# A change to a kernel

A Trainium2 kernel in raw Bass. Each change is traced through the code before it is run; then its result is given, and at the end why.

## The inputs

From the reference program:

~~~python
kernel_name = 'mk_gnn_ffn_d4_gnn_r64_d198d8'
~~~

The reference program's inputs, by name, type and shape:

~~~text
x: float32 [128, 768]
src: int32 [4224]
dst: int32 [4224]
edge_weight: float32 [4224]
L0_gnn_W1: float32 [768, 6144]
L0_gnn_a_src1: float32 [8, 768]
L0_gnn_a_dst1: float32 [8, 768]
L0_gnn_b1: float32 [6144]
L0_gnn_W2: float32 [6144, 768]
L0_gnn_a_src2: float32 [1, 768]
L0_gnn_a_dst2: float32 [1, 768]
L0_gnn_b2: float32 [768]
L0_ffn_v_w: float32 [768]
L0_ffn_v_b: float32 []
L0_ffn_gate_w: float32 [768, 8]
L0_ffn_gate_b: float32 [8]
L0_ffn_w1: float32 [8, 768, 48]
L0_ffn_b1: float32 [8, 48]
L0_ffn_w2: float32 [8, 48, 768]
L0_ffn_b2: float32 [8, 768]
L0_ffn_out_w: float32 [2, 768]
L0_ffn_out_b: float32 [768]
L0_ffn_bk_scale: float32 [768]
L1_gnn_W: float32 [768, 768]
L1_gnn_b: float32 [768]
L1_ffn_Wg: float32 [768, 4]
L1_ffn_bg: float32 [4]
L1_ffn_Wge: float32 [4, 768, 8]
L1_ffn_bge: float32 [4, 8]
L1_ffn_W1: float32 [32, 768, 48]
L1_ffn_b1: float32 [32, 48]
L1_ffn_W2: float32 [32, 48, 768]
L1_ffn_b2: float32 [32, 768]
L2_gnn_Wd: float32 [768, 24]
L2_gnn_bd: float32 [24]
L2_gnn_Wu: float32 [24, 768]
L2_gnn_bu: float32 [768]
L2_gnn_W1: float32 [768, 256]
L2_gnn_b1: float32 [256]
L2_gnn_W2: float32 [256, 768]
L2_gnn_b2: float32 [768]
L2_ffn_w_in: float32 [64, 768]
L2_ffn_g_in: float32 [768]
L2_ffn_w_out: float32 [768, 32]
L2_ffn_g_out: float32 [32]
L3_gnn_W1: float32 [768, 768]
L3_gnn_b1: float32 [768]
L3_gnn_W2: float32 [768, 768]
L3_gnn_b2: float32 [768]
L3_ffn_wq: float32 [768, 768]
L3_ffn_bq: float32 [768]
L3_ffn_wk: float32 [768, 768]
L3_ffn_bk: float32 [768]
L3_ffn_wv: float32 [768, 768]
L3_ffn_bv: float32 [768]
L3_ffn_wo: float32 [768, 768]
L3_ffn_bo: float32 [768]
L3_ffn_ln1_g: float32 [768]
L3_ffn_ln1_b: float32 [768]
L3_ffn_ln2_g: float32 [768]
L3_ffn_ln2_b: float32 [768]
L3_ffn_fc1_w: float32 [48, 768]
L3_ffn_fc1_b: float32 [48]
L3_ffn_fc2_w: float32 [768, 48]
L3_ffn_fc2_b: float32 [768]
L3_ffn_r_ln_g: float32 [768]
L3_ffn_r_ln_b: float32 [768]
L3_ffn_r_in_w: float32 [512, 768]
L3_ffn_r_in_b: float32 [512]
L3_ffn_r_o1_w: float32 [512, 1024]
L3_ffn_r_o1_b: float32 [512]
L3_ffn_r_o2_w: float32 [256, 512]
L3_ffn_r_o2_b: float32 [256]
L3_ffn_r_o3_w: float32 [4, 256]
L3_ffn_r_o3_b: float32 [4]
L3_ffn_lra_down: float32 [3, 256, 768]
L3_ffn_lra_up: float32 [3, 768, 256]
~~~

## The kernel

This version passes the check below. Parts that the changes do not touch are left out, as marked.

~~~python
import concourse.bass as bass
from concourse import mybir
from contextlib import ExitStack
F32 = mybir.dt.float32
BF16 = mybir.dt.bfloat16
I32 = mybir.dt.int32
ALU = mybir.AluOpType
ACT = mybir.ActivationFunctionType
AX = mybir.AxisListType
P = 128
D = 768
C = D // P
# ... lines 13 to 15 left out
EC = EDGES // P
HEADS1 = 8
WIN = 512
# ... lines 19 to 31 left out
BIT = 32
RHD = 512
AH, AD = 12, 64
MLP = 48
HALVES = ((0, WIN), (WIN, D))
EVEN = D // 2
POSITION = [0, 4, 1, 5, 2, 6, 3, 7, 8, 10, 9, 11]
# ... lines 39 to 75 left out
def build(nc, a, out):
    ctx = ExitStack()
    with ctx:
        def sb(name, shape, dt=F32):
            return ctx.enter_context(nc.sbuf_tensor(name, shape, dt))
        def sem(name):
            return ctx.enter_context(nc.semaphore(name))
# ... lines 83 to 86 left out
        xT = sb("xT", [P, C, P])
# ... lines 88 to 90 left out
        g4 = sb("g4", [P, D])
        h1 = sb("h1", [P, 2 * D])
        h2 = sb("h2", [P, 2 * D])
        avec = sb("avec", [P, 2 * D])
# ... lines 95 to 130 left out
        ps = ctx.enter_context(nc.psum_tensor("ps", [P, 8 * WIN], F32))
        def bank(n, w=WIN, off=0, rows_=P):
            return ps[0:rows_, n * WIN + off:n * WIN + off + w]
        def head_psum(par):
            return ps[:, 0:D] if par == 0 else ps[:, WIN + 256:WIN + 256 + D]
        def score_ps(at):
            return ps[:, at * P:(at + 1) * P] if at < 10 else ps[:, (at + 2) * P:(at + 3) * P]
        def hat_at(c):
            return bank(4 + c // 2, P, c % 2 * P) if c < 5 else bank(7, P)
        ident = shiftm[:, P:2 * P]
# ... lines 141 to 146 left out
        state = h2[:, 384:416]
        prod = h2[:, 512:672]
        w_in_q = g2[:, 256:448].bitcast(BF16)
        w_out_q = g3[0:BIT, 256:640].bitcast(BF16)
        bits = h2[:, 0:384].bitcast(BF16)
        bitsT = h2[:, 384:768].bitcast(BF16)
        SMALL = 16 * 7
        S = {}
        def s(name):
            if name not in S:
                S[name] = sem(name)
            return S[name]
# ... lines 159 to 166 left out
        for u, parts in enumerate(UNITS):
# ... lines 168 to 193 left out
        fc2T = h1[:, 0:C * (MLP + 1)]
        lower, upper = slice(0, MLP + 1), slice(64, 64 + MLP + 1)
        woT, wo_mid = h1[:, 512:512 + C * BIT], h1[0:2 * BIT, D:D + EVEN]
        y_two = g1[:, 2 * P:2 * P + 2 * BIT]
        def even(at, n):
            return bank(at + n, EVEN)
# ... lines 200 to 221 left out
        def _(sp):
            def load_avec(h):
                wait(sp, "alpha_ready", h)
                sp.dma_start(avec[:], a["gat_a"][bass.ds(h, 1), :].broadcast_to([P, 2 * D])).then_inc(S["avec_in"], 16)
# ... lines 226 to 271 left out
            for n, (lo, hi) in enumerate(HALVES):
# ... lines 273 to 276 left out
        def _(pool):
            def link(ins):
                chained(pool, "pool_step", ins)
            def inverse_root(k, root=rstd[:], of=var[:], half=mhalf):
                pool.wait_ge(s("var_ready"), k)
                pool.tensor_tensor(root, of, half, ALU.pow).then_inc(s("rstd_ready"), 1)
# ... lines 283 to 290 left out
            pool.tensor_copy(identb[:], ident).then_inc(s("constants"), 1)
# ... lines 292 to 342 left out
            load_row(avec[:], "l1_b1", 2 * D)
# ... lines 344 to 348 left out
            pool.dma_start(g4[0:BIT, :], a["l2_wout"]).then_inc(s("in_wout"), 16)
# ... lines 350 to 356 left out
            load_row(avec[:, 0:D], "l3_b1")
            load_row(avec[:, D:2 * D], "bv")
# ... lines 359 to 368 left out
            load_row(avec[:, 0:D], "bo")
            inverse_root(11)
        @block.scalar
        def _(act):
            def copy(dst, src):
                return nc.scalar.activation(dst, src, ACT.Copy)
            def link(ins):
                chained(act, "act_step", ins)
            def part_T(k):
                for n in (0, 2):
                    act.wait_ge(s("T_ps"), 3 * k - 2 + n)
                    copy(xT[:, 2 * n:2 * n + 2, :], bank(4 + n, 2 * P).rearrange("p (c n) -> p c n", n=P)) \
# ... lines 381 to 388 left out
            def head_rows(h, par):
# ... lines 390 to 393 left out
                copy(h1[:, par * D:(par + 1) * D], head_psum(par)).then_inc(S["h_rows"], 1)
# ... lines 395 to 398 left out
            def head_attnT(h, par):
                wait(act, "attnT_ps", h + 1)
                copy(attnT[:, par, :], bank(7, P, 384)).then_inc(S["attnT_ready"], 1)
# ... lines 402 to 410 left out
            for n, name in enumerate(("dst", "src")):
# ... lines 412 to 431 left out
            copy(h1[:, 0:WIN], bank(4)).then_inc(s("gat2_rows"), 1)
# ... lines 433 to 438 left out
            nc.scalar.activation(h1[:, 0:H0], h1[:, 0:H0], ACT.Gelu_apprx_tanh).then_inc(s("gelu0"), 1)
            act.wait_ge(s("hid0_ps"), 1)
            copy(h1[:, H0:2 * H0], ps[:, 4 * WIN:4 * WIN + H0]).then_inc(s("hid0T"), 1)
            act.wait_ge(s("l2_ps"), 1)
            copy(wuT, bank(6, C * (DOWN + 1))).then_inc(s("l2_copied"), 1)
            act.wait_ge(s("l2_ps"), 2)
            copy(up_first, bank(1, HID2, 0, DOWN + 1)).then_inc(s("l2_copied"), 1)
# ... lines 446 to 451 left out
            def hidden_gelu(g):
                act.wait_ge(s("hid1_ready"), g + 1)
                nc.scalar.activation(h1[:, g * H0:(g + 1) * H0], h1[:, g * H0:(g + 1) * H0], ACT.Gelu) \
                    .then_inc(s("gelu1"), 1)
            def hidden_T(g):
                act.wait_ge(s("hid1_ps"), g + 1)
                copy(h2[:, g * H0:(g + 1) * H0], bank(4 + g % 2, H0)).then_inc(s("hid1T"), 1)
# ... lines 459 to 467 left out
            copy(woT, bank(7, C * BIT)).then_inc(s("early_copied"), 1)
# ... lines 469 to 474 left out
            for t in range(4):
                last = copy(h1[t // 2 * BIT:(t // 2 + 1) * BIT, D + t % 2 * D // 4:D + (t % 2 + 1) * D // 4],
                            ps[t * BIT:(t + 1) * BIT, 3 * WIN:3 * WIN + D // 4])
            last.then_inc(s("early_copied"), 1)
            act.wait_ge(s("l2_ps"), 6)
            copy(g3[:, 0:HID2], bank(2, HID2)).then_inc(s("l2_copied"), 1)
# ... lines 481 to 485 left out
            for n, signal in enumerate(("T_outer_ready", "T_inner_ready", "T_outer_ready")):
                act.wait_ge(s("T_ps"), 16 + n)
                nc.scalar.activation(xT[:, 2 * n:2 * n + 2, :], bank(4 + n, 2 * P).rearrange("p (c n) -> p c n", n=P),
                                     ACT.Copy, scale=-1.0).then_inc(s(signal), 1)
            act.wait_ge(s("mlp_ps"), 1)
            copy(fold_row, bank(7, MLP, 0, 2)).then_inc(s("mlp_copied"), 1)
            act.wait_ge(s("bits_ps"), 1)
            copy(bitsT[:, 0:D // 2], bank(4, D // 4).bitcast(BF16)).then_inc(s("bitsT_ready"), 1)
            act.wait_ge(s("gated"), 1)
            nc.scalar.activation(g1[:, 2 * BIT:3 * BIT], g1[:, BIT:2 * BIT], ACT.Exp, scale=-1.0).then_inc(s("gate_exp"), 1)
            act.wait_ge(s("bits_ps"), 4)
            copy(zT[0:2 * BIT, :], bank(6, P, 2 * P, 2 * BIT)).then_inc(s("early_copied"), 1)
            for n in range(2):
                act.wait_ge(s("early_ps"), 4 + n)
                copy(g1[:, n * EVEN:(n + 1) * EVEN], even(2, n)).then_inc(s("early_copied"), 1)
            act.wait_ge(s("early_ps"), 7)
            nc.scalar.activation(xn[:, EVEN:D], even(2, 1), ACT.Relu).then_inc(s("early_copied"), 1)
            part_T(7)
            act.wait_ge(s("mlp_ps"), 2)
            copy(fold_rows, bank(7, 2 * MLP, 2 * P)).then_inc(s("mlp_copied"), 1)
            for c in range(C):
                nc.scalar.activation(fc1w[:, c, :], fc1w[:, c, :], ACT.Copy, scale=col("ln2_g", c))
            act.wait_ge(s("mlp_ps"), 3)
            copy(fc2T, bank(7, C * (MLP + 1))).then_inc(s("mlp_copied"), 1)
            nc.scalar.activation(cell("scrap"), mhalf[:], ACT.Gelu)
            act.wait_ge(s("xb_ready"), 4)
            act.wait_ge(s("mlp_ps"), 4)
            for part in (lower, upper):
                copy(row1[part, 0:EVEN], ps[part, 2 * WIN:2 * WIN + EVEN]).then_inc(s("mlp_copied"), 1)
            affine_T("zhatT_ps", xT[:].rearrange("p c n -> p (c n)"), "r_ln", "xrT")
            affine_T("zhatT_ps", g1, "ln1", "xaT")
            for f in range(4):
                act.wait_ge(s("rin_ps"), f + 1)
                nc.scalar.activation(h1[:, f * P:(f + 1) * P], bank(f % 2, P), ACT.Gelu, bias=col("r_in_b", f)) \
                    .then_inc(s("eT_ready"), 1)
            for f in range(4):
                act.wait_ge(s("ro1_ps"), f + 1)
                nc.scalar.activation(h1[:, 512 + f * P:512 + (f + 1) * P], bank(6 + f % 2, P), ACT.Gelu,
                                     bias=col("r_o1_b", f)).then_inc(s("h1T_ready"), 1)
            for f in range(2):
                act.wait_ge(s("ro2_ps"), f + 1)
                nc.scalar.activation(h1[:, 1024 + f * P:1024 + (f + 1) * P], bank(f % 2, P), ACT.Gelu,
                                     bias=col("r_o2_b", f)).then_inc(s("h2T_ready"), 1)
            for h in range(AH):
                if h % 4 == 0:
                    act.wait_ge(s("smax"), h // 4 + 1)
                if h == 0:
                    act.wait_ge(s("ro3_ps"), 1)
                nc.scalar.activation(h1[:, h * P:(h + 1) * P], score_ps(h), ACT.Exp,
                                     bias=cell("s_negmax", AH)[:, h:h + 1], scale=AD ** -0.5,
                                     accum_out=cell("s_sum", AH)[:, h:h + 1]).then_inc(s("sexp"), 1)
# ... lines 537 to 546 stand in the diff
                copy(xT[:, 2 * n:2 * n + 2, :], bank((6, 7, 4)[n], 2 * P).rearrange("p (c n) -> p c n", n=P)) \
                    .then_inc(s("T_outer_ready"), 1)
            act.wait_ge(s("mlp_rows"), 1)
            nc.scalar.activation(fold_rows[:, 0:MLP], fold_rows[:, MLP:2 * MLP], ACT.Gelu).then_inc(s("mlp_copied"), 1)
            act.wait_ge(s("mlp_ps"), 6)
            copy(zT[:], bank(5, P, 2 * P)).then_inc(s("mlp_copied"), 1)
            part_T(9)
        @block.vector
        def _(dve):
            def link(ins):
                chained(dve, "dve_step", ins)
            def statistics(n, src):
                lo, hi = HALVES[n]
                nc.vector.bn_stats(stats[:, n, :], src[:, lo:hi]).then_inc(S["dve_step"], 1)
                used["dve_step"] += 1
                if n == 1:
                    dve.wait_ge(S["dve_step"], used["dve_step"])
            def whiten(k):
                link(nc.vector.bn_aggr(mv[:], stats[:].rearrange("p a b -> p (a b)")))
                nc.vector.tensor_scalar(var[:], mv[:, 1:2], LN_EPS, None, ALU.add).then_inc(s("var_ready"), 1)
                dve.wait_ge(s("rstd_ready"), k)
            def normalise(k, dst, src, signal):
                whiten(k)
                for lo, hi in ((0, D // 2), (D // 2, D)):
                    nc.vector.tensor_scalar(dst[:, lo:hi], src[:, lo:hi], mv[:, 0:1], rstd[:], ALU.subtract, ALU.mult) \
                        .then_inc(s(signal), 1)
            def centre(k):
                link(nc.vector.bn_aggr(mv[:], stats[:].rearrange("p a b -> p (a b)")))
                nc.vector.tensor_scalar(var[:], mv[:, 1:2], LN_EPS, None, ALU.add).then_inc(s("var_ready"), 1)
                for lo, hi in ((0, D // 2), (D // 2, D)):
                    nc.vector.tensor_scalar(xn[:, lo:hi], x[:, lo:hi], mv[:, 0:1], None, ALU.subtract) \
                        .then_inc(s("xn_ready"), 1)
            def scaled(dst, product, bias):
                return nc.vector.scalar_tensor_tensor(out=dst, in0=product, scalar=rstd[:], in1=bias, op0=ALU.mult,
                                                      op1=ALU.add)
            def affine_T(name, dst, vectors, signal):
                for value, chunks in ((2, (2, 3)), (4, (5,))):
                    dve.wait_ge(s(name), value)
                    for c in chunks:
                        last = nc.vector.tensor_scalar(dst[:, c * P:(c + 1) * P], hat_at(c), col(vectors + "_g", c),
                                                       col(vectors + "_b", c), ALU.mult, ALU.add)
                    last.then_inc(s(signal + "_inner"), 1)
            def part_T(k):
                dve.wait_ge(s("T_ps"), 3 * k - 1)
                nc.vector.tensor_copy(xT[:, 2:4, :], bank(5, 2 * P).rearrange("p (c n) -> p c n", n=P)) \
                    .then_inc(s("T_inner_ready"), 1)
            dve.wait_ge(S["x_in"], 16)
            for n in range(2):
                statistics(n, x)
# ... lines 596 to 604 left out
            def head_alphas(h, par):
# ... lines 606 to 608 left out
                hp = h1[:, par * D:(par + 1) * D]
                link(nc.vector.tensor_tensor_reduce(g3[:], hp, avec[:, 0:D], 1.0, 0.0, ALU.mult, ALU.add,
                                                    alpha[:, par, 0:1]))
                nc.vector.tensor_tensor_reduce(g4[:], hp, avec[:, D:2 * D], 1.0, 0.0, ALU.mult, ALU.add,
# ... lines 613 to 630 left out
            def head_z(h):
# ... lines 632 to 634 left out
                nc.vector.tensor_tensor(g1[:].rearrange("p (c n) -> p c n", n=P),
                                        ps[:, 6 * WIN:6 * WIN + D].rearrange("p (c n) -> p c n", n=P),
# ... lines 637 to 639 left out
            def head_elu(h, par):
# ... lines 641 to 643 left out
                nc.vector.scalar_tensor_tensor(out=h2[:, par * D:(par + 1) * D], in0=g2[:], scalar=-1.0, in1=g1[:],
# ... lines 645 to 674 left out
            link(nc.vector.tensor_tensor(adj1T[:], count[:], ident, ALU.add))
            half_adjacency(0, adj1T)
            def weigh_edges(n):
                for at in range(20 * n, min(20 * n + 20, 3 * EC)):
                    e, k = at // 3, at % 3
                    last_ = nc.vector.tensor_scalar(oh_src[:, 1 + k, e, :], iotab, idxb[:, 1, e:e + 1], ewb[:, k, e:e + 1],
                                                    ALU.is_equal, ALU.mult)
                last_.then_inc(s("ew_rows"), 1)
# ... lines 683 to 691 left out
            for lv in range(7):
                for d, off in enumerate((P + 2 ** lv, P - 2 ** lv)):
# ... lines 694 to 700 left out
            for k in range(2):
                link(nc.vector.tensor_tensor_reduce(g3[:, 0:WIN], h1[:, 0:WIN], avec[:, k * D:k * D + WIN], 1.0, 0.0, ALU.mult,
                                                    ALU.add, share[:, k:k + 1]))
            dve.wait_ge(S["hprod"], 9)
            for k in range(2):
                link(nc.vector.tensor_tensor_reduce(g3[:, WIN:D], bank(5, D - WIN), avec[:, k * D + WIN:(k + 1) * D], 1.0, 0.0,
                                                    ALU.mult, ALU.add, share[:, 2 + k:3 + k]))
            nc.vector.tensor_tensor(alpha[:, 0, :], share[:, 0:2], share[:, 2:4], ALU.add).then_inc(S["alpha_ready"], 1)
            nc.vector.tensor_copy(h1[:, WIN:D], bank(5, D - WIN)).then_inc(S["h_rows"], 1)
# ... lines 710 to 712 left out
            link(nc.vector.tensor_tensor(adj2T[:], bank(3, P, P), ident, ALU.add))
# ... lines 714 to 716 left out
            def add_residual(k, at, base, worth_each=None):
                for n, (lo, hi) in enumerate(HALVES):
                    dve.wait_ge(s("rows_ps"), 2 * k - 1 + n)
                    part = ps[:, at + lo:at + hi]
# ... lines 721 to 812 left out
            scaled(h1[:, 0:H0], bank(0, H0), row("l0_b1")).then_inc(s("hid0_ready"), 1)
            green_level(3)
            dve.wait_ge(s("gelu0"), 1)
            nc.vector.tensor_tensor(grouped(h1[:, 0:H0], E0, F0), grouped(h1[:, 0:H0], E0, F0),
# ... lines 817 to 825 left out
            for m, (vector, block_, at) in enumerate(((pq[:, 0, :], w_blk, 0), (r_vec, q_blk, 2))):
                nc.vector.tensor_tensor(terms[:, 0:8].rearrange("p (c r) -> p c r", c=2)[:, :, at:at + 2],
# ... lines 828 to 855 left out
            add_residual(2, 2 * WIN, x)
# ... lines 857 to 876 left out
            def hidden_bias(g):
                dve.wait_ge(s("hid1_mm"), g + 1)
                scaled(h1[:, g * H0:(g + 1) * H0], bank(g, H0), avec[:, g * H0:(g + 1) * H0]).then_inc(s("hid1_ready"), 1)
            def hidden_scale(g):
                dve.wait_ge(s("gelu1"), g + 1)
                v = grouped(h1[:, g * H0:(g + 1) * H0], E0, F0)
# ... lines 883 to 899 left out
            nc.vector.tensor_reduce(wabs[0:BIT, 1:2], g4[0:BIT, :], AX.X, ALU.add, apply_absolute_value=True) \
                .then_inc(s("wsum_ready"), 1)
            dve.wait_ge(s("wsum_ps"), 1)
            for n, size in enumerate((2 * BIT * D, BIT * D)):
# ... lines 904 to 909 left out
            link(nc.vector.tensor_scalar(g1[0:BIT, :], g4[0:BIT, :], winv[0:BIT, 1:2], ROUND, ALU.mult, ALU.add))
# ... lines 911 to 936 left out
            def integers(dst, tmp, root, n, parts):
# ... lines 938 to 941 left out
                for first, op0, second, op1 in ((scale, ALU.mult, ROUND, ALU.add), (ROUND, ALU.subtract, 127.0, ALU.min)):
                    base = used["dve_step"]
                    for k, (lo, hi) in enumerate(cuts):
# ... lines 945 to 949 left out
                for k, (lo, hi) in enumerate(cuts):
# ... lines 951 to 975 left out
            bits_y = h2[:, 0:BIT // 2].bitcast(BF16)
# ... lines 977 to 982 left out
            nc.vector.tensor_copy(bitsT[0:BIT, 0:P], ps[0:BIT, 4 * WIN:4 * WIN + P // 2].bitcast(BF16)) \
# ... lines 984 to 986 left out
            nc.vector.tensor_scalar(adj_scaled[:], adj1T[:], rstd[:], None, ALU.mult).then_inc(s("adj_scaled"), 1)
            dve.wait_ge(s("early_ps"), 6)
            nc.vector.tensor_scalar(xn[:, 0:EVEN], even(2, 0), 0.0, None, ALU.max).then_inc(s("node_rows"), 1)
            part_T(7)
            dve.wait_ge(S["xb_ready"], 4)
            add_residual(7, 0, xb)
            link(nc.vector.bn_aggr(mv[:], stats[:].rearrange("p a b -> p (a b)")))
            nc.vector.tensor_scalar(both_var[:, 1:2], mv[:, 1:2], 1.0 + LN_EPS, LN_EPS * LN_EPS, ALU.mult, ALU.add) \
                .then_inc(s("var_ready"), 1)
            nc.vector.tensor_scalar(both_var[:, 0:1], mv[:, 1:2], LN_EPS, None, ALU.add).then_inc(s("var_ready"), 1)
            dve.wait_ge(s("rstd_ready"), 9)
            for lo, hi in ((0, D // 2), (D // 2, D)):
                nc.vector.tensor_scalar(g1[:, lo:hi], x[:, lo:hi], mv[:, 0:1], both_root[:, 1:2], ALU.subtract, ALU.mult) \
                    .then_inc(s("zhat_ready"), 1)
            affine_T("zhatT_ps", xT[:].rearrange("p c n -> p (c n)"), "r_ln", "xrT")
            affine_T("zhatT_ps", g1, "ln1", "xaT")
            link(nc.vector.tensor_scalar(xn[:], x[:], mv[:, 0:1], both_root[:, 0:1], ALU.subtract, ALU.mult))
            def biased_T(dst, ps_at, bias):
                return nc.vector.tensor_tensor(dst.rearrange("p (c n) -> p c n", n=P),
                                               ps[:, ps_at:ps_at + D].rearrange("p (c n) -> p c n", n=P),
                                               bias.unsqueeze(2).broadcast_to([P, C, P]), ALU.add)
            dve.wait_ge(s("eT_ready"), 4)
            gmean = cell("router_mean", 4)
            link(nc.vector.tensor_reduce(gmean, h1[:, 0:512].rearrange("p (f n) -> p f n", n=P)[:, :, 1:P], AX.X, ALU.add))
            nc.vector.tensor_scalar(gmean, gmean, 1.0 / (P - 1), None, ALU.mult).then_inc(s("gmean_ready"), 1)
            dve.wait_ge(s("q_ps"), 1)
            biased_T(g2[:], 2 * WIN, col("bq")).then_inc(s("q_ready"), 1)
            dve.wait_ge(s("k_ps"), 1)
            biased_T(g3[:], 4 * WIN, col("bk")).then_inc(s("k_ready"), 1)
            dve.wait_ge(s("ro3_ps"), 1)
            lg, bit, nbit, sel = cell("router_logits", 4), cell("bits", 2), cell("not_bits", 2), cell("selected", 3)
            link(nc.vector.tensor_tensor(lg, bank(5, 4, 256), row("r_o3_b"), ALU.add))
            link(nc.vector.tensor_tensor(bit, lg[:, 1:4:2], lg[:, 0:4:2], ALU.is_gt))
            link(nc.vector.memset(bit[0:1, :], 1.0))
            link(nc.vector.tensor_scalar(nbit, bit, -1.0, 1.0, ALU.mult, ALU.add))
            link(nc.vector.tensor_tensor(sel[:, 0:1], nbit[:, 0:1], nbit[:, 1:2], ALU.mult))
            link(nc.vector.tensor_tensor(sel[:, 1:2], nbit[:, 0:1], bit[:, 1:2], ALU.mult))
            nc.vector.tensor_tensor(sel[:, 2:3], bit[:, 0:1], nbit[:, 1:2], ALU.mult).then_inc(s("router_done"), 1)
            negmax, total = cell("s_negmax", AH), cell("s_sum", AH)
            for g in range(3):
                dve.wait_ge(s("s_ps"), g + 1)
                m = negmax[:, 4 * g:4 * g + 4]
                sc = bank(g).rearrange("p (h n) -> p h n", n=P)
                if g == 2:
                    sc = ps[:, 2 * WIN:4 * WIN].rearrange("p (b h n) -> p b h n", b=2, n=P)[:, :, 0:2, :]
                link(nc.vector.tensor_reduce(m, sc, AX.X, ALU.max, negate=True))
                nc.vector.tensor_scalar(m, m, AD ** -0.5, None, ALU.mult).then_inc(s("smax"), 1)
            for g in range(3):
                dve.wait_ge(s("sexp"), 4 * g + 4)
                link(nc.vector.reciprocal(total[:, 4 * g:4 * g + 4], total[:, 4 * g:4 * g + 4]))
# ... lines 1037 to 1052 stand in the diff
                                               scalar=bit[:, 0:1], in1=g3[:, lo:hi], op0=ALU.mult, op1=ALU.add) \
                    .then_inc(s("h_res"), 1)
                dve.wait_ge(s("h_res"), n + 1)
                statistics(n, g1)
            link(nc.vector.bn_aggr(mv[:], stats[:].rearrange("p a b -> p (a b)")))
            nc.vector.tensor_scalar(var[:], mv[:, 1:2], LN_EPS, None, ALU.add).then_inc(s("var_ready"), 1)
            dve.wait_ge(s("T_ps"), 23)
            nc.vector.tensor_copy(xT[:, 2:4, :], bank(7, 2 * P).rearrange("p (c n) -> p c n", n=P)) \
                .then_inc(s("T_inner_ready"), 1)
            shift = cell("mean_share")
            dve.wait_ge(s("rstd_ready"), 10)
            link(nc.vector.tensor_scalar(shift, mv[:, 0:1], rstd[:], -1.0, ALU.mult, ALU.mult))
            dve.wait_ge(s("mlp_copied"), 2)
            link(nc.vector.scalar_tensor_tensor(out=fold_rows[:, MLP:2 * MLP], in0=fold_rows[:, 0:MLP], scalar=shift,
                                                in1=fold_rows[:, MLP:2 * MLP], op0=ALU.mult, op1=ALU.add))
            dve.wait_ge(s("mlp_ps"), 5)
            nc.vector.scalar_tensor_tensor(out=fold_rows[:, MLP:2 * MLP], in0=bank(5, MLP), scalar=rstd[:],
                                           in1=fold_rows[:, MLP:2 * MLP], op0=ALU.mult, op1=ALU.add) \
                .then_inc(s("mlp_rows"), 1)
            link(nc.vector.tensor_copy(mlp, bit[:, 1:2].broadcast_to([P, P])))
            dve.wait_ge(s("mlp_copied"), 6)
            nc.vector.tensor_scalar(mlp.rearrange("p (a b) -> p a b", b=64)[:, :, 0:MLP],
                                    fold_rows[:, 0:MLP].unsqueeze(1).broadcast_to([P, 2, MLP]), bit[:, 1:2], None, ALU.mult) \
                .then_inc(s("mlp_rows"), 1)
            link(nc.vector.tensor_tensor(xb[:], x[:], g1[:], ALU.add))
            for k, lo, hi in ((0, 0, 256), (1, 256, EVEN), (1, EVEN, 512), (2, 512, D)):
                n = lo // EVEN
                if lo % EVEN == 0:
                    dve.wait_ge(s("rank_ps"), 1 + n)
                nc.vector.tensor_scalar(g4[:, lo:hi], even(2, n)[:, lo - n * EVEN:hi - n * EVEN], sel[:, k:k + 1], None,
                                        ALU.mult).then_inc(s("rank_rows"), 1)
            part_T(9)
            for n in range(2):
                dve.wait_ge(s("mlp_ps"), 7 + n)
                link(nc.vector.tensor_tensor(xb[:, n * EVEN:(n + 1) * EVEN], even(0, n), xb[:, n * EVEN:(n + 1) * EVEN],
                                             ALU.add))
            for n, (lo, hi) in enumerate(HALVES):
                dve.wait_ge(s("final_ps"), n + 1)
                nc.vector.tensor_tensor(xb[:, lo:hi], ps[:, 2 * WIN + lo:2 * WIN + hi], xb[:, lo:hi], ALU.add) \
                    .then_inc(s("result_ready"), 1)
        @block.tensor
        def _(pe):
            mm, tr = nc.tensor.matmul, nc.tensor.transpose
            def stay_warm(n, spare=7):
                some = shiftm[:].bitcast(BF16)
                for _ in range(n):
                    mm(bank(spare), some[:, 0:P], some[:, 0:WIN], start=True, stop=True)
            def warm_until(n, name, value):
                stay_warm(n)
# ... lines 1102 to 1104 left out
            def transpose_rows(src, name, before):
                for c in range(C):
                    if c in before:
                        pe.wait_ge(s(name), before[c])
                    last = tr(T_at(c), src[:, c * P:(c + 1) * P], ident)
# ... lines 1110 to 1118 left out
            def transpose_hats(src, name, signal):
                for c in range(C):
                    if c % 3 == 0:
                        pe.wait_ge(s(name), 1 + c // 3)
                    last = tr(hat_at(c), src[:, c * P:(c + 1) * P], ident)
# ... lines 1124 to 1132 left out
            def turn_fc2():
                pe.wait_ge(s("in_fc2"), 32)
                pe.wait_ge(s("mlp_copied"), 2)
                for c in range(C):
                    last_ = tr(bank(7, MLP + 1, c * (MLP + 1)), row0[lower, c * P:(c + 1) * P],
                               ident[0:MLP + 1, 0:MLP + 1])
                last_.then_inc(s("mlp_ps"), 1)
            def product(k, u, name, at, signal, between=None):
                wait_unit(pe, u)
                w = unit(u, name, "p (c n) -> p c n", c=C)
                for lo, hi in HALVES:
                    if between is not None and lo > 0:
                        between()
                    for c in range(C):
                        if lo == 0:
                            wait_T(k, c)
                        last = mm(ps[:, at + lo:at + hi], xT[:, c, :], w[:, c, lo:hi], start=(c == 0), stop=(c == C - 1))
                    last.then_inc(s(signal), 1)
            def head_product(n, par, in_value, after_first=None, halfway=None):
# ... lines 1152 to 1155 left out
                at = 0 if par == 0 else WIN + 256
                parts = ((0, WIN), (WIN, D)) if par == 0 else ((256, D), (0, 256))
                for lo, hi in parts:
# ... lines 1159 to 1162 left out
                    for c in range(C):
                        if c == 3 and lo == parts[0][0] and halfway is not None:
                            halfway()
                        last = mm(ps[:, at + lo:at + hi], xT[:, c, :], w[:, c, lo:hi], start=(c == 0), stop=(c == C - 1))
                return last
            def score_row(h, par):
# ... lines 1169 to 1171 left out
                mm(bank(7, P, 256), alpha[:, par, 0:1].broadcast_to([P, P]), ident, start=True, stop=True) \
                    .then_inc(s("score_row_ps"), 1)
            def turn_attention(h):
                wait(pe, "attn_ready", h + 1)
                wait(pe, "attnT_ready", h)
                tr(bank(7, P, 384), att[:, 1, :], ident).then_inc(S["attnT_ps"], 1)
            def aggregate_head(h, par):
# ... lines 1179 to 1181 left out
                for c in range(C):
                    last = mm(ps[:, 6 * WIN + c * P:6 * WIN + (c + 1) * P], h1[:, par * D + c * P:par * D + (c + 1) * P],
                              attnT[:, par, :], start=True, stop=True)
                last.then_inc(S["agg_ready"], 1)
            def head_second(n, par, in_value, chunks=range(C)):
# ... lines 1187 to 1190 left out
                for c in chunks:
                    for lo, hi in HALVES:
                        last = mm(ps[:, 4 * WIN + lo:4 * WIN + hi], h2[:, par * D + c * P:par * D + (c + 1) * P],
# ... lines 1194 to 1199 left out
            def turn_adjacency(n, adjT):
                pe.wait_ge(s("adj_half"), n + 1)
                tr(bank(3, P), adjT[:], ident).then_inc(s("adj_ps"), 1)
# ... lines 1203 to 1211 left out
            for c in range(C):
                wait_T(1, c)
                pe.wait_ge(S[first_chunk(c)], 16)
                for lo, hi in HALVES:
                    last = mm(ps[:, lo:hi], xT[:, c, :], w[:, c, lo:hi], start=(c == 0), stop=(c == C - 1))
            last.then_inc(S["hprod"], 1)
            def count_edges():
                pe.wait_ge(s("onehots"), 2)
                for e in range(EC):
                    last_ = mm(bank(3, P), oh_dst[:, e, :], oh_src[:, 0, e, :], start=(e == 0), stop=(e == EC - 1))
                last_.then_inc(s("counted"), 1)
# ... lines 1223 to 1243 left out
            for (lo, hi), signal in zip(HALVES, ("gat2_first", "hprod")):
                for c in range(C):
                    last = mm(ps[:, 4 * WIN + lo:4 * WIN + hi], h2[:, D + c * P:D + (c + 1) * P], w[:, c, lo:hi],
# ... lines 1247 to 1254 left out
            for lo, hi in HALVES:
                mm(ps[:, lo:hi], attnT[:, 0, :], h1[:, lo:hi], start=True, stop=True).then_inc(s("rows_ps"), 1)
# ... lines 1257 to 1262 left out
            def hidden_first(c):
                return mm(bank(0, H0), xT[:, c, :], w[:, c, :], start=(c == 0), stop=(c == C - 1))
            for c in range(C):
                wait_T(2, c)
                last = mm(bank(7, E0 + 1), xT[:, c, :], gatew[:, c * (E0 + 1):(c + 1) * (E0 + 1)],
# ... lines 1268 to 1272 left out
            def shift_green(lv):
                pe.wait_ge(s("green_state"), lv + 1)
                for d, off in enumerate((P - 2 ** lv, P + 2 ** lv)):
# ... lines 1276 to 1286 left out
            for c in range(3):
                last = tr(ps[:, 4 * WIN + c * P:4 * WIN + (c + 1) * P], h1[:, c * P:(c + 1) * P], ident)
# ... lines 1289 to 1294 left out
            for c in range(3):
                for lo, hi in HALVES:
                    last = mm(ps[:, 2 * WIN + lo:2 * WIN + hi], h1[:, H0 + c * P:H0 + (c + 1) * P], w[:, c, lo:hi],
# ... lines 1298 to 1302 left out
            tr(bank(7, P, 0, 11), comb[:, 0:11], ident).then_inc(s("combT_ps"), 1)
            wait_unit(pe, U_L2)
            w = unit(U_L2, "l2_wu")
            for c in range(C):
                last = tr(bank(6, DOWN + 1, c * (DOWN + 1)), w[:, c * P:(c + 1) * P], ident[0:DOWN + 1, 0:DOWN + 1])
# ... lines 1308 to 1310 left out
            for lo, hi in HALVES:
                mm(ps[:, 2 * WIN + lo:2 * WIN + hi], combT[:], g3[:, lo:hi], start=False, stop=True) \
# ... lines 1313 to 1328 left out
            for c in range(C):
                wait_T(4, c)
                last = mm(bank(7, n36), xT[:, c, :], gatew1[:, c * n36:(c + 1) * n36], start=(c == 0), stop=(c == C - 1))
            last.then_inc(s("gate_ps"), 1)
            def hidden(g):
# ... lines 1334 to 1337 left out
                for c in range(C):
                    last_ = mm(bank(g, H0), xT[:, c, :], weights[:, c, lo:lo + H0], start=(c == 0), stop=(c == C - 1))
                last_.then_inc(s("hid1_mm"), 1)
            def turn_hidden(g):
# ... lines 1342 to 1344 left out
                for c in range(3):
                    last_ = tr(bank(4 + g % 2, P, c * P), h1[:, g * H0 + c * P:g * H0 + (c + 1) * P], ident)
                last_.then_inc(s("hid1_ps"), 1)
            def hidden_out(g):
# ... lines 1349 to 1352 left out
                for lo, hi in HALVES:
                    for c in range(3):
                        last_ = mm(ps[:, lo:hi], h2[:, g * H0 + c * P:g * H0 + (c + 1) * P],
                                   weights[:, 3 * (g % 2) + c, lo:hi], start=False, stop=(g == 3 and c == 2))
                    if g == 3:
                        last_.then_inc(s("rows_ps"), 1)
                return last_
# ... lines 1360 to 1362 left out
            tr(bank(7, P, 0, 32), comb[:, 0:32], ident).then_inc(s("combT_ps"), 1)
# ... lines 1364 to 1369 left out
            for lo, hi in HALVES:
                mm(ps[:, lo:hi], combT[0:32, :], g1[0:32, lo:hi], start=True, stop=False)
# ... lines 1372 to 1382 left out
            for c in range(C):
                last = tr(bank(7, BIT, c * BIT), g1[0:BIT, c * P:(c + 1) * P], ident[0:BIT, 0:BIT])
# ... lines 1385 to 1390 left out
            for c in range(C):
                for t in range(4):
                    last = mm(ps[t * BIT:(t + 1) * BIT, 3 * WIN:3 * WIN + quarter], woT[:, c * BIT:(c + 1) * BIT],
                              w[:, c, t * quarter:(t + 1) * quarter], start=(c == 0), stop=(c == C - 1),
                              tile_position=(0, t * BIT))
# ... lines 1396 to 1399 left out
            for c in range(C):
                wait_T(5, c)
                last = mm(bank(7, P, 0, DOWN), w[:, c, :], xT[:, c, :], start=(c == 0), stop=(c == C - 1))
            last.then_inc(s("l2_ps"), 1)
            w = unit(U_L2, "l2_w1", "p (c n) -> p c n", c=C)
            for c in range(C):
                mm(bank(0, HID2), xT[:, c, :], w[:, c, :], start=(c == 0), stop=False)
            mm(bank(1, HID2), ident, row("l2_b1"), start=True, stop=False)
# ... lines 1408 to 1420 left out
            for lo, hi in HALVES:
                for c in range(2):
                    last = mm(ps[:, lo:hi], g3[:, c * P:(c + 1) * P], w[:, c, lo:hi], start=(c == 0), stop=(c == 1))
# ... lines 1424 to 1434 left out
            def early(n, chunks):
                for c in chunks:
                    if n == 0:
                        wait_T(6, c)
                    last_ = mm(even(2, n), xT[:, c, :], w[:, c, n * EVEN:(n + 1) * EVEN], start=(c == 0), stop=False)
                return last_
            early(0, range(0, 4))
            pe.wait_ge(s("constants"), 2)
            for c in range(C):
                if c % 3 == 0:
                    pe.wait_ge(s("bits_ready"), 1 + c // 3)
                last = tr(bank(4 + c // 3, P // 2, c % 3 * P // 2).bitcast(BF16), bits[:, c * P:(c + 1) * P], identb[:])
# ... lines 1447 to 1458 left out
            tr(ps[0:BIT, 4 * WIN:4 * WIN + P // 2].bitcast(BF16), h2[:, 0:BIT // 2].bitcast(BF16), identb[:]) \
                .then_inc(s("bits_ps"), 1)
            pe.wait_ge(s("bits_ready"), 4)
            tr(bank(6, P, 2 * P, 2 * BIT), y_two, ident).then_inc(s("bits_ps"), 1)
            pe.wait_ge(s("bitsT_ready"), 3)
            for lo, hi in HALVES:
                mm(ps[:, lo:hi], bitsT[0:BIT, 0:P], w_out_q[:, lo:hi], start=True, stop=True).then_inc(s("rows_ps"), 1)
            pe.wait_ge(s("early_copied"), 5)
            for n in range(2):
                mm(even(2, n), zT[n * BIT:(n + 1) * BIT, :], wo_mid[n * BIT:(n + 1) * BIT, :], start=False, stop=True,
                   tile_position=(n * BIT, 0)).then_inc(s("early_ps"), 1)
# ... lines 1470 to 1472 left out
            for n in range(2):
                pe.wait_ge(s("early_copied"), 6 + n)
                mm(even(2, n), ident, avec[:, n * EVEN:(n + 1) * EVEN], start=True, stop=False)
# ... lines 1476 to 1479 left out
            mm(bank(7, MLP, 2 * P), ident[0:2, 0:1].broadcast_to([2, P]), fold_row, start=True, stop=True)
            mm(bank(7, MLP, 2 * P + MLP), ident[0:2, 1:2].broadcast_to([2, P]), fold_row, start=True, stop=False)
            mm(bank(7, MLP, 2 * P + MLP), bias1[0:MLP, 1:2].broadcast_to([MLP, P]), ident[0:MLP, 0:MLP], start=False,
# ... lines 1483 to 1495 left out
            def join_mlp(chunks):
                for c in chunks:
                    for n, part in enumerate((lower, upper)):
                        last_ = mm(ps[part, 2 * WIN:2 * WIN + EVEN], fc2T[:, c * (MLP + 1):(c + 1) * (MLP + 1)],
                                   w[:, c, n * EVEN:(n + 1) * EVEN], start=(c == 0), stop=(c == C - 1),
                                   tile_position=(0, 64 * n))
                return last_
            join_mlp(range(0, 4))
            def product_T(weights, first_bank, outs, operand, signal, emptied=None, ready=None):
                chunks = weights.shape[1]
                for o in range(outs):
                    if emptied is not None and o >= 2:
                        pe.wait_ge(s(emptied), o - 1)
                    to = ps[:, first_bank * WIN + o * P:first_bank * WIN + (o + 1) * P]
                    if emptied is not None:
                        to = bank(first_bank + o % 2, P)
                    for c in range(chunks):
                        if o == 0 and ready is not None:
                            ready(c)
                        last_ = mm(to, weights[:, c, o * P:(o + 1) * P], operand(c), start=(c == 0), stop=(c == chunks - 1))
                    if emptied is not None or o == outs - 1:
                        last_.then_inc(s(signal), 1)
            def affine_ready(name, c):
                if c in (0, 4):
                    pe.wait_ge(s(name + "_outer"), 1 + c // 4)
                if c in (2, 5):
                    pe.wait_ge(s(name + "_inner"), c // 2)
            transpose_hats(g1, "zhat_ready", "zhatT_ps")
            join_mlp(range(4, C)).then_inc(s("mlp_ps"), 1)
            wait_unit(pe, U_RIN)
            product_T(unit(U_RIN, "r_in", "p (c n) -> p c n", c=C), 0, 4, lambda c: xT[:, c, :], "rin_ps", emptied="eT_ready",
                      ready=lambda c: affine_ready("xrT", c))
            wait_unit(pe, U_Q)
            for c in range(C):
                affine_ready("xaT", c)
            pe.wait_ge(s("mlp_copied"), 5)
            product_T(unit(U_Q, "wq", "p (c n) -> p c n", c=C), 2, C, lambda c: g1[:, c * P:(c + 1) * P], "q_ps")
            wait_unit(pe, U_RO1)
            pe.wait_ge(s("gmean_ready"), 1)
            gmean = cell("router_mean", 4)
            def node_or_mean(c):
                return h1[:, c * P:(c + 1) * P] if c < 4 else gmean[:, c - 4:c - 3].broadcast_to([P, P])
            product_T(unit(U_RO1, "r_o1", "p (c n) -> p c n", c=8), 6, 4, node_or_mean, "ro1_ps", emptied="h1T_ready")
            wait_unit(pe, U_K)
            product_T(unit(U_K, "wk", "p (c n) -> p c n", c=C), 4, C, lambda c: g1[:, c * P:(c + 1) * P], "k_ps")
            pe.wait_ge(s("h1T_ready"), 4)
            product_T(unit(U_RIN, "r_o2", "p (c n) -> p c n", c=4), 0, 2,
                      lambda c: h1[:, 512 + c * P:512 + (c + 1) * P], "ro2_ps", emptied="h2T_ready")
            def scores():
                pe.wait_ge(s("h2T_ready"), 2)
                w3 = unit(U_RIN, "r_o3", "p (c n) -> p c n", c=2)
                for c in range(2):
                    last = mm(bank(5, 4, 256), h1[:, 1024 + c * P:1024 + (c + 1) * P], w3[:, c, :], start=(c == 0), stop=(c == 1))
                last.then_inc(s("ro3_ps"), 1)
                pe.wait_ge(s("q_ready"), 1)
                for h in range(AH):
                    r0, c = (h % 2) * AD, h // 2
                    last = mm(score_ps(POSITION[h]), g2[r0:r0 + AD, c * P:(c + 1) * P], g3[r0:r0 + AD, c * P:(c + 1) * P],
# ... lines 1554 to 1559 stand in the diff
            for lo, hi in HALVES:
                for c in range(C):
                    last = mm(ps[:, 6 * WIN + lo:6 * WIN + hi], g1[:, c * P:(c + 1) * P], w[:, c, lo:hi],
# ... lines 1563 to 1591 stand in the diff
                if c % 4 == 0:
                    pe.wait_ge(s("h_res"), 1 + c // 4)
                last = tr(bank((6, 7, 4)[c // 2], P, c % 2 * P), g1[:, c * P:(c + 1) * P], ident)
                if c % 2:
                    last.then_inc(s("T_ps"), 1)
            w = unit(U_DOWN, "down", "p (c n) -> p c n", c=C)
            for n in range(2):
                for c in range(C):
                    if n == 0:
                        wait_T(8, c)
                    if n == 0 and c == 4:
                        for k in range(C):
                            last = mm(bank(5, MLP), xT[:, k, :], fc1w[:, k, :], start=(k == 0), stop=(k == C - 1))
                        last.then_inc(s("mlp_ps"), 1)
                    if n == 1 and c == 4:
                        pe.wait_ge(s("mlp_rows"), 2)
                        tr(bank(5, P, 2 * P), mlp, ident).then_inc(s("mlp_ps"), 1)
                    mm(even(2, n), xT[:, c, :], w[:, c, n * EVEN:(n + 1) * EVEN], start=(c == 0), stop=False)
            pe.wait_ge(s("mlp_copied"), 7)
            for n, part in enumerate((lower, upper)):
                mm(even(2, n), zT[part, :], row1[part, 0:EVEN], start=False, stop=True, tile_position=(64 * n, 0)) \
                    .then_inc(s("rank_ps"), 1)
            for n, part in enumerate((lower, upper)):
                mm(even(0, n), zT[part, :], row0[part, n * EVEN:(n + 1) * EVEN], start=True, stop=True,
                   tile_position=(64 * n, 0)).then_inc(s("mlp_ps"), 1)
            transpose_rows(g4, "rank_rows", {0: 1, 2: 2, 3: 3, 4: 4})
            product(9, U_UP, "up", 2 * WIN, "final_ps")
def chunked(np, w):
    k, n = w.shape
    return np.ascontiguousarray(w.reshape(k // P, P, n).transpose(1, 0, 2).reshape(P, k // P * n))
def lay_out(np, i):
    a = {"x": i["x"], "edge_weight": i["edge_weight"].reshape(P, EC)}
    a["src"], a["dst"] = i["src"].reshape(P, EC), i["dst"].reshape(P, EC)
    a["gat_w1"] = i["L0_gnn_W1"].reshape(C, P, HEADS1, D).transpose(2, 1, 0, 3).reshape(HEADS1, P, UNIT)
    a["gat_w2"] = i["L0_gnn_W2"].reshape(HEADS1, C, P, D).transpose(0, 2, 1, 3).reshape(HEADS1, P, UNIT)
    a["gat_a"] = np.concatenate([np.concatenate([i["L0_gnn_a_src1"], i["L0_gnn_a_src2"]]),
                                 np.concatenate([i["L0_gnn_a_dst1"], i["L0_gnn_a_dst2"]])], axis=1)
    a["gat_b2"] = i["L0_gnn_b2"]
    a["gatew"] = chunked(np, np.concatenate([i["L0_ffn_gate_w"], i["L0_ffn_v_w"][:, None]], axis=1))
    a["l0_w1"] = chunked(np, i["L0_ffn_w1"].transpose(1, 0, 2).reshape(D, H0))
    a["l0_w2"] = chunked(np, i["L0_ffn_w2"].reshape(H0, D))
    a["l0_tail"] = np.concatenate([i["L0_ffn_b2"], i["L0_ffn_out_w"], i["L0_ffn_out_b"][None]])
    a["bk_scale"] = i["L0_ffn_bk_scale"]
    a["l1_w"] = chunked(np, i["L1_gnn_W"])
    a["l1_b"] = i["L1_gnn_b"]
    a["gatew1"] = chunked(np, np.concatenate([i["L1_ffn_Wg"], i["L1_ffn_Wge"].transpose(1, 0, 2).reshape(D, G1N * E1N)],
                                             axis=1))
    w1 = i["L1_ffn_W1"].transpose(1, 0, 2).reshape(D, H1N)
    a["l1f_w1a"], a["l1f_w1b"] = chunked(np, w1[:, :D]), chunked(np, w1[:, D:])
# ... lines 1641 to 1681 left out
~~~

## The check

Each version is built for the chip and then run in the instruction-level simulator with its race detector on. The run must end, and the outputs must be finite and agree with the reference within bounds. A version can fail by a data race, a semaphore race, a deadlock, NaN or inf, wrong values, a read of memory that it has not written, or a refusal by the build. The simulator fills memory that was never written with NaN and refuses most reads of bytes that still belong to an earlier tile.

## Change 1, to the kernel above

~~~diff
--- before.py
+++ after.py
@@ -537,10 +537,10 @@
             for g in range(3):
                 act.wait_ge(s("pT_ps"), g + 1)
                 copy(h2[:, g * 512:(g + 1) * 512], bank((4, 5, 3)[g])).then_inc(s("pT_ready"), 1)
-            o_ps = ps[:, 0:AH * P].rearrange("p (c b n) -> p c b n", b=2, n=P)
-            for n, (lo, hi) in enumerate(((0, 4), (4, C))):
+            for n in (0, 2):
                 act.wait_ge(s("oT_ps"), n + 1)
-                copy(xT[0:AD, lo:hi, :], o_ps[0:AD, lo:hi, 0, :]).then_inc(s("o_even_ready"), 1)
+                copy(xT[:, 2 * n:2 * n + 2, :], bank(n, 2 * P).rearrange("p (c n) -> p c n", n=P)) \
+                    .then_inc(s("o_outer_ready"), 1)
             nc.scalar.activation(cell("scrap"), mhalf[:], ACT.Gelu)
             for n in (0, 2):
                 act.wait_ge(s("T_ps"), 22 + n)
@@ -1037,16 +1037,20 @@
                 v = h1[:, 512 * g:512 * g + 512].rearrange("p (h n) -> p h n", n=P)
                 nc.vector.tensor_tensor(v, v, total[:, 4 * g:4 * g + 4].unsqueeze(2).broadcast_to([P, 4, P]), ALU.mult) \
                     .then_inc(s("p_ready"), 1)
-            dve.wait_ge(s("v_ps"), 1)
+            def heads_values(n):
+                lo, hi = HALVES[n]
+                dve.wait_ge(s("v_ps"), n + 1)
+                nc.vector.tensor_tensor(g4[:, lo:hi], ps[:, 6 * WIN + lo:6 * WIN + hi], avec[:, D + lo:D + hi], ALU.add) \
+                    .then_inc(s("v_ready"), 1)
             dve.wait_ge(s("in_bv"), 16)
-            nc.vector.tensor_tensor(g4[:], ps[:, 6 * WIN:6 * WIN + D], avec[:, D:2 * D], ALU.add).then_inc(s("v_ready"), 1)
+            heads_values(0)
             dve.wait_ge(s("in_bo"), 16)
             link(nc.vector.scalar_tensor_tensor(out=g3[:], in0=avec[:, 0:D], scalar=bit[:, 0:1], in1=xn[:], op0=ALU.mult,
                                                 op1=ALU.add))
-            o_ps = ps[:, 0:AH * P].rearrange("p (c b n) -> p c b n", b=2, n=P)
-            for n, (lo, hi) in enumerate(((0, 4), (4, C))):
-                dve.wait_ge(s("oT_ps"), n + 1)
-                nc.vector.tensor_copy(xT[AD:P, lo:hi, :], o_ps[AD:P, lo:hi, 1, :]).then_inc(s("o_odd_ready"), 1)
+            heads_values(1)
+            dve.wait_ge(s("oT_ps"), 2)
+            nc.vector.tensor_copy(xT[:, 2:4, :], bank(1, 2 * P).rearrange("p (c n) -> p c n", n=P)) \
+                .then_inc(s("o_inner_ready"), 1)
             for n, (lo, hi) in enumerate(HALVES):
                 dve.wait_ge(s("wo_ps"), n + 1)
                 nc.vector.scalar_tensor_tensor(out=g1[:, lo:hi], in0=ps[:, 4 * WIN + lo:4 * WIN + hi],
@@ -1554,6 +1558,11 @@
                               start=True, stop=True)
                     if h in (6, 7, 11):
                         last.then_inc(s("s_ps"), 1)
+            def turn_probabilities(g):
+                pe.wait_ge(s("p_ready"), g + 1)
+                for h in range(4):
+                    last_ = tr(bank((4, 5, 3)[g], P, h * P), h1[:, (4 * g + h) * P:(4 * g + h + 1) * P], ident)
+                last_.then_inc(s("pT_ps"), 1)
             wait_unit(pe, U_V)
             pe.wait_ge(s("k_ready"), 1)
             w = unit(U_V, "wv", "p (c n) -> p c n", c=C)
@@ -1563,29 +1572,38 @@
                               start=(c == 0), stop=(c == C - 1))
                     if lo == 0 and c == 0:
                         scores()
-            last.then_inc(s("v_ps"), 1)
-            pT_banks = (4, 5, 3)
-            for g in range(3):
-                pe.wait_ge(s("p_ready"), g + 1)
-                for h in range(4):
-                    last = tr(bank(pT_banks[g], P, h * P), h1[:, (4 * g + h) * P:(4 * g + h + 1) * P], ident)
-                last.then_inc(s("pT_ps"), 1)
+                    if lo > 0 and c == 2:
+                        turn_probabilities(1)
+                last.then_inc(s("v_ps"), 1)
+                if lo == 0:
+                    turn_probabilities(0)
+            turn_probabilities(2)
+            def out_at(c):
+                return bank(c // 2, P, c % 2 * P)
+            def heads_out(c):
+                for half in range(2):
+                    at = POSITION[2 * c + half]
+                    last_ = mm(out_at(c)[half * AD:(half + 1) * AD],
+                               g4[:, c * P + half * AD:c * P + (half + 1) * AD], h2[:, at * P:(at + 1) * P],
+                               start=True, stop=True, tile_position=(0, half * AD))
+                return last_
             pe.wait_ge(s("v_ready"), 1)
-            for at in range(AH):
-                h = POSITION.index(at)
-                if at % 4 == 0:
-                    pe.wait_ge(s("pT_ready"), at // 4 + 1)
-                last = mm(ps[:, h * P:(h + 1) * P], g4[:, (h // 2) * P:(h // 2 + 1) * P], h2[:, at * P:(at + 1) * P],
-                          start=True, stop=True)
-                if at in (7, 11):
+            pe.wait_ge(s("pT_ready"), 2)
+            for c in range(C):
+                if c == 4:
+                    pe.wait_ge(s("v_ready"), 2)
+                    pe.wait_ge(s("pT_ready"), 3)
+                last = heads_out(c)
+                if c % 2:
                     last.then_inc(s("oT_ps"), 1)
             wait_unit(pe, U_O)
             w = unit(U_O, "wo", "p (c n) -> p c n", c=C)
             for lo, hi in HALVES:
                 for c in range(C):
                     if lo == 0 and c in (0, 4):
-                        pe.wait_ge(s("o_even_ready"), 1 + c // 4)
-                        pe.wait_ge(s("o_odd_ready"), 1 + c // 4)
+                        pe.wait_ge(s("o_outer_ready"), 1 + c // 4)
+                    if lo == 0 and c == 2:
+                        pe.wait_ge(s("o_inner_ready"), 1)
                     last = mm(ps[:, 4 * WIN + lo:4 * WIN + hi], xT[:, c, :], w[:, c, lo:hi], start=(c == 0), stop=(c == C - 1))
                 last.then_inc(s("wo_ps"), 1)
             for c in range(C):
~~~

### Trace

1. The hunks.
- ScalarE: two full-partition copies from `bank(0)` and `bank(2)` into `xT[:, 0:2]` and `xT[:, 4:6]`. They wait on `oT_ps` 1 and 3 and signal `o_outer_ready`.
- VectorE: the value bias is split into `heads_values(0)` (bank 6, `g4[:, 0:512]`) and `heads_values(1)` (bank 7, `g4[:, 512:768]`), waiting on `v_ps` 1 and 2. One copy goes from bank 1 into `xT[:, 2:4]` after `oT_ps` 2 and signals `o_inner_ready`.
- TensorE: `turn_probabilities(g)` writes banks 4, 5, 3.
- TensorE: `v_ps` rises once per half and the transposes move into the `wv` product. `heads_out(c)` writes column tiles into banks 0 to 2, `oT_ps` rises three times, and the `wo` waits are renamed.

2. TensorE order after the change:
- lo=0: c=0, then `scores()`, then c=1..5 into bank 6, with `v_ps`=1 on c=5.
- `turn_probabilities(0)`.
- lo=512: c=0..2 into bank 7, `turn_probabilities(1)`, c=3..5, `v_ps`=2.
- `turn_probabilities(2)`.

`last.then_inc(s("v_ps"), 1)` stays on the c=5 matmul.

3. Can the waits form a cycle? On VectorE, `p_ready` 1..3 come before `heads_values(0)`. They need `sexp` 4, 8, 12, which need `smax` and `ro3_ps`, which need `s_ps`. All of these come from `scores()`, issued before any transpose. `heads_values(1)` needs `v_ps` 2, which TensorE reaches after `p_ready` 2 only. ScalarE copies `pT` after its twelve Exps, and needs `pT_ps` 1..3. `oT_ps` needs `v_ready` and `pT_ready`, neither of which waits on `oT_ps`. Counts reached: `v_ps` 2, `v_ready` 2, `pT_ps` 3, `oT_ps` 3 (c=1, 3, 5), `o_outer_ready` 2, `o_inner_ready` 1. Each wait is at or under its count, and each semaphore has one incrementing engine.

4. Do the earlier transposes hit a bank still being read?
- g=0 writes bank 4 after `p_ready` 1. The last reader is `biased_T(g3[:], 4 * WIN, ...)`, closed by `pe.wait_ge(s("k_ready"), 1)`.
- g=1 writes bank 5 after `p_ready` 2. `lg` reads `bank(5, 4, 256)` inside `link(...)`, earlier on VectorE than the `p_ready` increments.
- g=2 writes bank 3, which holds `score_ps(10)` and `score_ps(11)` at columns 1536..1792. `p_ready` 3 follows `dve.wait_ge(s("sexp"), 12)`, and the Exps follow `smax` 3, so both readers are done.

These are the same waits the removed loop carried.

5. Does an interleaved transpose break the open `wv` group? The Trainium skill, "PSUM — Partial Sum Buffer", states that a first matmul clears written-bits only in the bank that holds its output. `turn_probabilities(1)` writes bank 5 while the group is in bank 7, so its bits survive. The lo=0 group in bank 6 is closed before g=0.

6. Does `heads_values(0)` collide with TensorE? It reads `ps[:, 3072:3584]`, bank 6 exactly, after `v_ps` 1. Meanwhile TensorE writes banks 4, 7, 5, 3, and banks 0, 1 only after `v_ready` 1. `heads_values(1)` reads `ps[:, 3584:3840]`, bank 7, after `v_ps` 2. The next writes to banks 6 and 7 are the `g1` transposes behind `h_res`, which VectorE raises later. `avec[:, D + lo:D + hi]` lies in the `bv` half and `in_bv` is awaited before both calls. The two calls write disjoint columns of `g4`, and the linked `g3` instruction between them touches neither.

7. `heads_out` by hand, `POSITION = [0, 4, 1, 5, 2, 6, 3, 7, 8, 10, 9, 11]`:
- c=0: at 0 and 4, `g4` columns 0:64 and 64:128, bank 0 columns 0:128.
- c=1: at 1 and 5, bank 0 columns 128:256.
- c=3: at 3 and 7, `g4` 384:512, bank 1 columns 128:256.
- c=4: at 8 and 10, `g4` 512:640, bank 2 columns 0:128.
- c=5: at 9 and 11, bank 2 columns 128:256.

For c<4, at ≤ 7 means `h2[:, 0:1024]`, covered by `pT_ready` 2, and `g4` below 512 is covered by `v_ready` 1. For c≥4 the waits are `v_ready` 2 and `pT_ready` 3.

8. Are the values the same? The old code put head h, with probabilities at `POSITION[h]`, against chunk h//2 and kept partitions 0:64 for even h and 64:128 for odd h. Those were the rows from `g4` columns `(h % 2) * 64` onward. The new matmul uses those 64 columns as the stationary operand and writes partitions `half * AD` onward. The copies map bank n columns 0:256 to chunks 2n and 2n+1, which agrees with `out_at(c)`. Every byte copied, 128 partitions × 256 columns, is written by four matmuls.

9. Is the operand legal? `out_at(c)[64:128]` starts at partition 64 with `tile_position=(0, 64)`, and both inputs start at partition 0. The Trainium skill, "TensorE: Matmul & The Clock Gate", requires the row position to match the inputs' start partition and the column position to match the output's. Both match. K=128, M=64, N=128, all fp32. The PSUM page allows different column tiles in one bank and forbids only different row tiles; all are row 0. Each matmul is `start=True, stop=True`, so clearing a neighbour's bits loses nothing.

10. Are banks 0 to 2 free when `heads_out` starts? c=0 now runs behind `pT_ready` 2 rather than per-group waits. ScalarE issued all twelve Exps before the copies. More firmly, `turn_probabilities(2)` waited on `p_ready` 3, hence `sexp` 12, so the scores in banks 0, 1, 2 have been read by both engines.

11. Do evacuations overlap writes to the same bank? `oT_ps` 1 sits on c=1 half 1, the last write to bank 0; matmuls complete in program order, as the TensorE page states. ScalarE reads bank 0 while TensorE writes banks 1 and 2. VectorE reads bank 1 after `oT_ps` 2. ScalarE reads bank 2 after `oT_ps` 3. Each bank has one reader. At the same time the `pT` copy of bank 3 is a different bank.

12. `xT` hazards. The earlier readers are the `r_in` matmuls, completed before any `oT_ps` increment. In `wo`, c=0 waits for `o_outer_ready` 1 (chunks 0, 1), c=2 for `o_inner_ready` 1 (chunks 2, 3), c=4 for `o_outer_ready` 2 (chunks 4, 5). All six are covered, and lo=512 follows. The `wo` product writes banks 4 and 5. Their `pT` copies ended at `pT_ready` 2, which TensorE awaited.

13. Later reuse. `even(2, n)` in `down` writes bank 2 and `even(0, n)` writes banks 0 and 1. All follow the three `wo` waits, which mark the copies complete. `g4` is rewritten after `rank_ps`, and later `xT` writes follow `T_ps`, both later on TensorE. The removed `o_even_ready` and `o_odd_ready` lose increments and waits together. `s()` creates the two new names in their place, so the count of semaphores is unchanged.

14. No fault was found in the printed lines. The riskiest new access is `heads_out(0..3)` writing banks 0 and 1 and reading `h2` and `g4` before the last probabilities are copied. It is closed by `pe.wait_ge(s("pT_ready"), 2)`, `pe.wait_ge(s("v_ready"), 1)` and the `p_ready` 3 wait in `turn_probabilities(2)`. The forecast is a pass.

Verdict before the run: it passes the check (chance of passing: 88 in 100).

### Result

The version passed the check.

## Why change 1 passed

A near version failed with a data race:

~~~text
PsumBankConflict: PSUM bank conflict (core 0): Activation READ(ps) and the earlier DVE READ(ps) both use PSUM bank 0, partitions 0-31, and nothing orders them: the earlier instruction is DVE instruction #525 and engine Activation is only synchronized with DVE instructions through #522.
Prior Instruction I-1441 : DVE TensorCopy wait:S[oT_ps]>=1 out=[dt.float32@xT_set+256:[[768, 128], [1, 256]]] in=[dt.float32@ps_set+256:[[4096, 128], [1, 256]]]  update:S[o_inner_ready]++1
Current Instruction I-508 : ACT Activation wait:S[oT_ps]>=1 out=[dt.float32@xT_set:[[768, 128], [1, 256]]] in=[dt.float32@ps_set:[[4096, 128], [1, 256]], 0, 1, 0] func=ActivationFunctionType.Copy  update:S[o_outer_ready]++1
~~~

From that version to this one:

~~~diff
--- before.py
+++ after.py
@@ -538,7 +538,7 @@
                 act.wait_ge(s("pT_ps"), g + 1)
                 copy(h2[:, g * 512:(g + 1) * 512], bank((4, 5, 3)[g])).then_inc(s("pT_ready"), 1)
-            for n, lo in enumerate((0, 4)):
+            for n in (0, 2):
                 act.wait_ge(s("oT_ps"), n + 1)
-                copy(xT[:, lo:lo + 2, :], ps[:, lo * P:(lo + 2) * P].rearrange("p (c n) -> p c n", n=P)) \
+                copy(xT[:, 2 * n:2 * n + 2, :], bank(n, 2 * P).rearrange("p (c n) -> p c n", n=P)) \
                     .then_inc(s("o_outer_ready"), 1)
             nc.scalar.activation(cell("scrap"), mhalf[:], ACT.Gelu)
@@ -1046,10 +1046,9 @@
             heads_values(0)
             dve.wait_ge(s("in_bo"), 16)
-            dve.wait_ge(s("s_ps"), 3)
             link(nc.vector.scalar_tensor_tensor(out=g3[:], in0=avec[:, 0:D], scalar=bit[:, 0:1], in1=xn[:], op0=ALU.mult,
                                                 op1=ALU.add))
             heads_values(1)
-            dve.wait_ge(s("oT_ps"), 1)
-            nc.vector.tensor_copy(xT[:, 2:4, :], ps[:, 2 * P:4 * P].rearrange("p (c n) -> p c n", n=P)) \
+            dve.wait_ge(s("oT_ps"), 2)
+            nc.vector.tensor_copy(xT[:, 2:4, :], bank(1, 2 * P).rearrange("p (c n) -> p c n", n=P)) \
                 .then_inc(s("o_inner_ready"), 1)
             for n, (lo, hi) in enumerate(HALVES):
@@ -1580,8 +1579,10 @@
                     turn_probabilities(0)
             turn_probabilities(2)
+            def out_at(c):
+                return bank(c // 2, P, c % 2 * P)
             def heads_out(c):
                 for half in range(2):
                     at = POSITION[2 * c + half]
-                    last_ = mm(ps[half * AD:(half + 1) * AD, c * P:(c + 1) * P],
+                    last_ = mm(out_at(c)[half * AD:(half + 1) * AD],
                                g4[:, c * P + half * AD:c * P + (half + 1) * AD], h2[:, at * P:(at + 1) * P],
                                start=True, stop=True, tile_position=(0, half * AD))
@@ -1589,12 +1590,11 @@
             pe.wait_ge(s("v_ready"), 1)
             pe.wait_ge(s("pT_ready"), 2)
-            for c in range(4):
+            for c in range(C):
+                if c == 4:
+                    pe.wait_ge(s("v_ready"), 2)
+                    pe.wait_ge(s("pT_ready"), 3)
                 last = heads_out(c)
-            last.then_inc(s("oT_ps"), 1)
-            pe.wait_ge(s("v_ready"), 2)
-            pe.wait_ge(s("pT_ready"), 3)
-            for c in range(4, C):
-                last = heads_out(c)
-            last.then_inc(s("oT_ps"), 1)
+                if c % 2:
+                    last.then_inc(s("oT_ps"), 1)
             wait_unit(pe, U_O)
             w = unit(U_O, "wo", "p (c n) -> p c n", c=C)
~~~

The output heads could most easily have broken at evacuation, where ScalarE and VectorE copy at the same time. `out_at(c)` returns `bank(c // 2, P, c % 2 * P)`, so each pair of chunks has its own bank. ScalarE reads `bank(n, 2 * P)` for n = 0 and 2, and VectorE reads `bank(1, 2 * P)`. With `if c % 2`, `oT_ps` rises on the last write to each bank (c = 1, 3, 5), and the readers wait for 1, 2 and 3.

The near version wrote `ps[half * AD:(half + 1) * AD, c * P:(c + 1) * P]`, which puts chunks 0 to 3 at columns 0:512, all in bank 0. I-508 (ScalarE, columns 0:256) and I-1441 (VectorE, columns 256:512) both waited only on `oT_ps` 1, so nothing ordered them.

The rule comes from the Trainium skill, "PSUM — Partial Sum Buffer": two engines in one bank and quadrant at once collide, even read against read and on disjoint columns. The message agrees.

The kernel before the change read shared banks after the same `oT_ps` value too. There ScalarE took `o_ps[0:AD]` and VectorE `o_ps[AD:P]`, different quadrants, which that page allows. Full-partition copies lose that protection. The new layout on a chip is not run.

The trace in hindsight. Step 11 decided it: "Each bank has one reader", with `oT_ps` 1, 2, 3 on the last writes to banks 0, 1, 2. Two steps slip, neither with effect on the verdict. Step 3 has `ro3_ps` need `s_ps`, but `scores()` raises `ro3_ps` before the first score matmul. Step 13 gives `even(2, n)` bank 2 alone, but n = 1 writes bank 3, whose `pT` copy ended at `pT_ready` 3, which TensorE awaited. Step 14 ranked `heads_out(0..3)` riskiest, while the near version failed at the evacuation that step 11 closed. Step 4 rested on left-out lines for `link` waiting on completion; that `s_ps` reaches 3 is printed in `if h in (6, 7, 11):`. Step 9 took the fp32 dtype of `g4` and `h2` from the printed default of `sb`. The run settles that the build accepts `out_at(c)[half * AD:(half + 1) * AD]` with `tile_position=(0, half * AD)`.

To carry over. When a change alters the PSUM layout or the partition range of an evacuation split between ScalarE and VectorE, compute the bank and quadrants of each engine's read. Check that reads released by the same semaphore, with nothing else ordering them, share no bank and quadrant; disjoint columns do not separate them.
